# A change to a kernel

A Trainium2 kernel in raw Bass. Each change is traced through the code before it is run; then its result is given, and at the end why.

## The inputs

From the reference program:

~~~python
kernel_name = 'mk_gps_d2_gnn_r32_20c6ea'
~~~

The reference program's inputs, by name, type and shape:

~~~text
x: float32 [3125, 256]
src: int32 [50000]
dst: int32 [50000]
L0_gnn_W1l: float32 [256, 256]
L0_gnn_b1l: float32 [256]
L0_gnn_W1r: float32 [256, 256]
L0_gnn_W2l: float32 [256, 256]
L0_gnn_b2l: float32 [256]
L0_gnn_W2r: float32 [256, 256]
L0_gnn_W3l: float32 [256, 256]
L0_gnn_b3l: float32 [256]
L0_gnn_W3r: float32 [256, 256]
L0_mix_Wqkv: float32 [256, 768]
L0_mix_Wout: float32 [256, 256]
L0_mix_gamma: float32 [256]
L0_ffn_attention_mask: float32 [8, 1, 1, 128]
L0_ffn_wr: float32 [256, 1]
L0_ffn_br: float32 [1]
L0_ffn_w1: float32 [256, 1024]
L0_ffn_b1: float32 [1024]
L0_ffn_w2: float32 [1024, 256]
L0_ffn_b2: float32 [256]
L1_gnn_W: float32 [256, 256]
L1_gnn_att_src: float32 [4, 64]
L1_gnn_att_dst: float32 [4, 64]
L1_gnn_bias: float32 [256]
L1_mix_w_qkv: float32 [256, 768]
L1_mix_b_qkv: float32 [768]
L1_mix_kln_g: float32 [32]
L1_mix_kln_b: float32 [32]
L1_mix_vln_g: float32 [32]
L1_mix_vln_b: float32 [32]
L1_mix_w1: float32 [256, 256]
L1_mix_b1: float32 [256]
L1_mix_w2: float32 [256, 256]
L1_mix_b2: float32 [256]
L1_ffn_sW1: float32 [256, 256]
L1_ffn_sb1: float32 [256]
L1_ffn_sW2: float32 [256, 128]
L1_ffn_sb2: float32 [128]
L1_ffn_sW3: float32 [128, 256]
L1_ffn_sb3: float32 [256]
L1_ffn_eW1: float32 [4, 256, 128]
L1_ffn_eb1: float32 [4, 128]
L1_ffn_eW2: float32 [4, 128, 64]
L1_ffn_eb2: float32 [4, 64]
L1_ffn_eW3: float32 [4, 64, 256]
L1_ffn_eb3: float32 [4, 256]
L1_ffn_gW: float32 [256, 4]
L1_ffn_gb: float32 [4]
~~~

## The kernel

This version passes the check below. Parts that the changes do not touch are left out, as marked.

~~~python
from contextlib import ExitStack
import concourse.bass as bass
from concourse import mybir
F32 = mybir.dt.float32
I32 = mybir.dt.int32
BF16 = mybir.dt.bfloat16
ALU = mybir.AluOpType
ACT = mybir.ActivationFunctionType
AX = mybir.AxisListType
N, D, E = 3125, 256, 50000
P = 125
NB = N // P
# ... lines 13 to 15 left out
U = 4
NG = -(-NT // U)
# ... lines 18 to 24 left out
TB = 4
TOK = TB * P
CHOSEN = max(1, N // 2) - 1
ds = bass.ds
def build(nc, I, out):
    with ExitStack() as ctx:
        def sb(name, shape, dt=F32):
            return ctx.enter_context(nc.sbuf_tensor(name, shape, dt))
        def sem(name):
            return ctx.enter_context(nc.semaphore(name))
        bigk = sb("bigk", [128, NB * D])
        bigv = sb("bigv", [128, NB * D])
# ... lines 37 to 43 left out
        eps = sb("eps", [128, 1])
        ones = sb("ones", [1, P])
# ... lines 46 to 51 left out
        rT = sb("rT", [128, 2, KC * 128])
        st6 = sb("st6", [128, NB, 6])
        mv = sb("mv", [128, NB, 3])
# ... lines 55 to 71 left out
        x1s = sb("x1s", [P, D])
        xls = sb("xls", [P, D])
        lst = sb("lst", [P, 2, 10])
# ... lines 75 to 92 left out
        PS = ctx.enter_context(nc.psum_tensor("PS", [128, 8, 512], F32))
        B = [PS[:, k, :] for k in range(8)]
        psH, psHM, psO = B[1:4]
        psQK, psV = B[4], B[5]
# ... lines 97 to 102 left out
        k_all, v_all, x1_all, q_all = by_block
        xin, h = q_all, x1_all
        xlT = bigk[:, 0:KC * N].rearrange("p (c n) -> p c n", c=KC)
        def blk(t, b):
            return t[:, ds(b, 1), :].rearrange("p a d -> p (a d)")
# ... lines 108 to 110 left out
        junk = bigv[0:P, N:2 * N]
        junk2 = bigv[0:P, 2 * N:2 * N + P]
# ... lines 113 to 127 left out
        Wkv = part(wA, at, KC, 2 * D)
# ... lines 129 to 134 left out
        gbk = bigv[0:P, 0:4 * D].rearrange("p (a d) -> p a d", a=2)
        kvn = bigv[0:P, 1024:1536]
        sq = bigv[0:P, 1536:2048]
        hs = bigv[0:P, 2048:2048 + D + 8]
        gbias = bigv[0:P, 2320:2320 + D]
# ... lines 140 to 146 stand in the diff
        wself = bigv[0:P, 5280:5280 + 4 * NB].rearrange("p (b h) -> p b h", b=NB)
        ss = bigv[0:P, 5380:5412]
        mx4 = bigv[0:P, 5412:5416]
        kx = bigv[0:4, 5416:5417]
        dg4 = bigv[0:4, 5420:5424]
        bmean = bigv[0:1, 5424:5440]
        gbr = bigv[0:1, 5440:5444]
        gl, gx, gr2, ga, gp = [bigv[0:P, 5444 + k * 4 * NB:5444 + (k + 1) * 4 * NB].rearrange("p (b h) -> p b h", b=NB) for k in range(5)]
        g1 = bigv[0:P, 5944:5944 + NB].rearrange("p (b h) -> p b h", b=NB)
# ... lines 156 to 163 left out
        sW1, sW2, sW3 = take(KC, D), take(KC, 128), take(1, D)
        eW1, eW2, eW3 = take(4, KC, 128), take(4, 64), take(4, D)
        gW, sb1, sb2, eb1, eb2 = take(KC, 4), take(KC), take(1), take(4), take(4)
        gT = bigq[:, 0:KC * TOK].rearrange("p (m n) -> p m n", m=KC)
        ffh = [bigq[:, k * TOK:(k + 1) * TOK] for k in range(11)]
# ... lines 169 to 174 left out
        wst = bigv[:, 3200:3200 + 6 * KC * D].rearrange("p (m c d) -> p m c d", m=6, c=KC)
# ... lines 176 to 205 left out
        s_gat = sem("s_gat")
# ... lines 207 to 225 left out
        s_w5 = sem("s_w5")
        s_w6 = sem("s_w6")
        s_a8 = sem("s_a8")
        s_x2 = sem("s_x2")
        s_x2sd = sem("s_x2sd")
        s_x2T = sem("s_x2T")
        s_x2Te = sem("s_x2Te")
        s_hkv = sem("s_hkv")
        s_hs = sem("s_hs")
# ... lines 235 to 240 stand in the diff
        s_pv = sem("s_pv")
        s_kvd = sem("s_kvd")
        s_k4 = sem("s_k4")
        s_k4p = sem("s_k4p")
# ... lines 245 to 255 left out
        s_m = sem("s_m")
        s_msd = sem("s_msd")
        s_mxT = sem("s_mxT")
        s_mxTe = sem("s_mxTe")
        s_mg = sem("s_mg")
        s_mge = sem("s_mge")
        s_gx = sem("s_gx")
        s_gxe = sem("s_gxe")
        s_e1 = sem("s_e1")
# ... lines 265 to 270 stand in the diff
        s_qx = sem("s_qx")
        s_km = sem("s_km")
        s_kmT = sem("s_kmT")
        s_kmB = sem("s_kmB")
# ... lines 275 to 296 left out
        def group_range(eng, b):
            return [eng.value_load(qrun[0:1, k, ds(b, 1)], min_val=k, max_val=NB * NG) for k in range(2)]
        def layer(eng, body):
            body(0, True, False, False)
            body(1, True, True, False)
            with eng.Fori(2, NB) as b:
                body(b, True, True, True)
            body(NB, False, True, True)
# ... lines 305 to 310 stand in the diff
                begin(b)
                with eng.If(q1 > q0):
                    with eng.Fori(q0, q1) as q:
                        step(b, q, b, q + 1)
                step(b, q1, None if last else b + 1, q1)
                end(b)
            with eng.Fori(0, NB - 1) as b:
                body(b, False)
            body(NB - 1, True)
        def ring(q, u):
            return ds(q % RG * U + u, 1)
        @block.sync
        def _(sp):
            sp.wait_ge(s_pad, 2)
            for a, e in enumerate((I["src"], I["dst"])):
# ... lines 326 to 328 left out
            for g in range(5):
                sp.dma_start(xin[0:P, 5 * g:5 * g + 5, :], I["x"].rearrange("(b p) d -> p b d", p=P)[:, 5 * g:5 * g + 5, :]).then_inc(s_x[g], 16)
            for k in range(3):
                sp.dma_start(wst[:, k, :, :], I[f"L0_gnn_W{k+1}l"].rearrange("(c p) d -> p c d", p=128)).then_inc(s_w, 16)
                sp.dma_start(wst[:, 3 + k, :, :], I[f"L0_gnn_W{k+1}r"].rearrange("(c p) d -> p c d", p=128)).then_inc(s_w, 16)
                sp.dma_start(bl[:, k, :], I[f"L0_gnn_b{k+1}l"].rearrange("(a d) -> a d", a=1)).then_inc(s_w, 16)
            sp.dma_start(Wqkv[:, :, :], I["L0_mix_Wqkv"].rearrange("(c p) d -> p c d", p=128)).then_inc(s_mixw, 16)
            sp.dma_start(Wout[:, :, :], I["L0_mix_Wout"].rearrange("(c p) d -> p c d", p=128)).then_inc(s_mixw, 16)
            sp.dma_start(gamma[:, :], I["L0_mix_gamma"].rearrange("(a d) -> a d", a=1).broadcast_to((P, D))).then_inc(s_mixw, 16)
            sp.dma_start(wr[:, :], I["L0_ffn_wr"].rearrange("(c p) o -> p (c o)", p=128), allow_slow_non_contiguous=True).then_inc(s_mixw, 16)
            sp.dma_start(br[:, :], I["L0_ffn_br"].rearrange("(a d) -> a d", a=1).broadcast_to((P, 1))).then_inc(s_mixw, 16)
            sp.dma_start(w1[:, :, :], I["L0_ffn_w1"].rearrange("(c p) d -> p c d", p=128)).then_inc(s_fw, 16)
            sp.dma_start(w2[:, :, :], I["L0_ffn_w2"].rearrange("(c p) d -> p c d", p=128)).then_inc(s_fw, 16)
            sp.dma_start(b1c[:, :], I["L0_ffn_b1"].rearrange("(c p) -> p c", p=128), allow_slow_non_contiguous=True).then_inc(s_fw, 16)
            sp.dma_start(b2r[:, :], I["L0_ffn_b2"].rearrange("(a d) -> a d", a=1)).then_inc(s_fw, 16)
# ... lines 344 to 346 left out
            for L in L4:
# ... lines 348 to 354 left out
                def results(b):
                    if L < 2:
# ... lines 357 to 359 left out
                        sp.sem_inc(s_hfree, 1)
                    else:
                        sp.wait_ge(s_ln, b * 12 + 1)
                        sp.dma_start(xs[:, :], I["x"][ds(b * P, P), :]).then_inc(s_xs, 16)
                own_rows(0)
                with sp.Fori(0, NB - 1) as b:
# ... lines 366 to 368 left out
            row = lambda t: t.rearrange("(a d) -> a d", a=1)
            sp.wait_ge(s_rw, NB)
            sp.wait_ge(s_a8, 1)
            sp.dma_start(Wg[:, :, 0:D], I["L1_gnn_W"].rearrange("(c p) d -> p c d", p=128)).then_inc(s_w4, 16)
            for a, w in enumerate((I["L1_gnn_att_src"], I["L1_gnn_att_dst"])):
# ... lines 374 to 376 left out
            wq = I["L1_mix_w_qkv"].rearrange("(c p) (h t e) -> c t p h e", p=128, t=3, e=32)
            for c in range(KC):
                for t in range(3):
                    to = Wq[:, c, :] if t == 0 else Wkv[:, c, (t - 1) * D:t * D]
                    sp.dma_start(to.rearrange("p (h e) -> p h e", h=8), wq[c, t]).then_inc(s_w4, 16)
            sp.dma_start(m1[:, :, :], I["L1_mix_w1"].rearrange("(c p) d -> p c d", p=128)).then_inc(s_w4, 16)
            sp.dma_start(m2[:, :, :], I["L1_mix_w2"].rearrange("(c p) d -> p c d", p=128)).then_inc(s_w4, 16)
            sp.dma_start(b1m[:, :], I["L1_mix_b1"].rearrange("(c p) -> p c", p=128), allow_slow_non_contiguous=True).then_inc(s_w4, 16)
            sp.wait_ge(s_rank, 4 * NB)
            for a, n in enumerate(("g", "b")):
                for k, t in enumerate(("kln", "vln")):
                    sp.dma_start(gbk[:, a, k * D:(k + 1) * D].rearrange("p (h e) -> p h e", h=8),
                                 I[f"L1_mix_{t}_{n}"].rearrange("(a b e) -> a b e", a=1, b=1).broadcast_to((P, 8, 32))).then_inc(s_w5, 16)
            bs = I["L1_mix_b_qkv"].rearrange("(a h t e) -> t a h e", a=1, t=3, e=32)
            for t in range(3):
                to = bq if t == 0 else bkv[:, (t - 1) * D:t * D]
# ... lines 393 to 400 stand in the diff
            sp.dma_start(sW2, I["L1_ffn_sW2"].rearrange("(c p) d -> p c d", p=128)).then_inc(s_w6, 16)
            sp.dma_start(sW3[:, 0, :], I["L1_ffn_sW3"]).then_inc(s_w6, 16)
            for k in range(4):
                sp.dma_start(eW1[:, k, :, :], I["L1_ffn_eW1"][k].rearrange("(c p) d -> p c d", p=128)).then_inc(s_w6, 16)
            sp.dma_start(eW2, I["L1_ffn_eW2"].rearrange("k p d -> p k d")).then_inc(s_w6, 16)
            sp.dma_start(eW3[0:64, :, :], I["L1_ffn_eW3"].rearrange("k p d -> p k d")).then_inc(s_w6, 16)
            sp.dma_start(gW, I["L1_ffn_gW"].rearrange("(c p) d -> p c d", p=128), allow_slow_non_contiguous=True).then_inc(s_w6, 16)
            sp.dma_start(sb1, I["L1_ffn_sb1"].rearrange("(c p) -> p c", p=128), allow_slow_non_contiguous=True).then_inc(s_w6, 16)
            sp.dma_start(sb2, I["L1_ffn_sb2"].rearrange("(p c) -> p c", c=1), allow_slow_non_contiguous=True).then_inc(s_w6, 16)
            sp.dma_start(eb1, I["L1_ffn_eb1"].rearrange("k p -> p k"), allow_slow_non_contiguous=True).then_inc(s_w6, 16)
            sp.dma_start(eb2[0:64, :], I["L1_ffn_eb2"].rearrange("k p -> p k"), allow_slow_non_contiguous=True).then_inc(s_w6, 16)
            with sp.Fori(0, NB) as b:
                sp.wait_ge(s_hs, b + 1)
                sp.dma_start(gtab[ds(b * P, P), :], hs[:, 0:GW]).then_inc(s_gst, 16)
                sp.wait_ge(s_gst, (b + 1) * 16)
                sp.sem_inc(s_hfree, 1)
            sp.wait_ge(s_gst, NB * 16)
            with sp.Fori(0, NB) as b:
# ... lines 419 to 425 stand in the diff
        def _(pool):
            pool.memset(ident[:, :], 1.0).then_inc(s_id, 1)
            pool.memset(G[:, :, D:GW], 1.0).then_inc(s_id, 1)
            pool.memset(idx[:, :], 0).then_inc(s_id, 1)
            pool.iota(bigv[:, 0:N].bitcast(I32), pattern=[[1, N]], base=0, channel_multiplier=0).then_inc(s_id, 1)
# ... lines 431 to 433 left out
            pool.memset(ones[:, :], 1.0).then_inc(s_id, 1)
            pool.memset(eps[:, :], EPS).then_inc(s_id, 1)
# ... lines 436 to 447 left out
            pool.affine_select(out=triu[:, :], in_=triu[:, :], compare_op=ALU.is_gt, fill=0.0,
                               base=0, pattern=[[1, P]], channel_multiplier=-1).then_inc(s_id, 1)
            pool.wait_ge(s_qe, 2)
            for L in range(4):
# ... lines 452 to 458 stand in the diff
                if L == 0:
                    pool.wait_ge(s_tab0, 5 * 16)
                elif L == 3:
                    pool.wait_ge(s_gst, NB * 16)
                else:
                    pool.wait_ge(s_sto, L * NB * 16)
                groups = pool.value_load(qrun[0:1, 1, NB - 1:NB], min_val=1, max_val=NB * NG)
                def gathers(q, slot):
                    pool.tensor_copy(idxc[:, slot:slot + U], idx[:, ds(q % NG * U, U)]).then_inc(s_ic[L], 1)
                    pool.wait_ge(s_ic[L], q + 1)
                    pool.wait_ge(s_free[L], q + 1)
                    for u in range(U):
                        if not isinstance(q, int):
                            pool.wait_ge(s_gath[L][u], q * 16)
                            pool.sem_inc(s_landed[L], 1)
# ... lines 474 to 476 left out
                with pool.Fori(1, groups, RG) as q:
                    for k in range(RG):
                        gathers(q + k, (k + 1) % RG * U)
                for u in range(LAG):
                    pool.wait_ge(s_gath[L][u], ((groups + (RG - 2)) // RG * RG + 1) * 16)
                    pool.sem_inc(s_landed[L], 1)
                pool.sem_inc(s_gdone, 1)
        @block.vector
        def _(dve):
# ... lines 486 to 488 left out
            dve.tensor_copy(iota[:, :], bigv[:, 0:N].bitcast(I32)).then_inc(s_cnt, 1)
# ... lines 490 to 668 left out
            for i in range(NB):
                dve.tensor_tensor_reduce(junk[:, P * i:P * i + P], wrow[:, P * i:P * i + P], ident[0:P, 0:P], 1.0, 0.0, ALU.mult, ALU.add, wcol[:, i:i + 1]).then_inc(s_wc, 1)
            dve.wait_ge(s_wc, NB + 1)
            for i in range(NB):
                lo, hi = P * i, P * i + P
                if i:
                    dve.wait_ge(s_rank, 4 * i - 1)
                    dve.tensor_scalar(junk[:, 0:lo], wrow[:, 0:lo], wcol[:, i:i + 1], 0.0, ALU.is_ge, ALU.add, accum_out=cnt[:, i, 0:1]).then_inc(s_rank, 1)
                if i < NB - 1:
                    dve.tensor_scalar(junk[:, hi:N], wrow[:, hi:N], wcol[:, i:i + 1], 0.0, ALU.is_gt, ALU.add, accum_out=cnt[:, i, 1:2]).then_inc(s_rank, 1)
                dve.scalar_tensor_tensor(out=junk[:, lo:hi], in0=wrow[:, lo:hi], scalar=wcol[:, i:i + 1], in1=tril[:, :], op0=ALU.is_ge, op1=ALU.mult, accum_out=cnt[:, i, 2:3]).then_inc(s_rank, 1)
                dve.scalar_tensor_tensor(out=junk2, in0=wrow[:, lo:hi], scalar=wcol[:, i:i + 1], in1=triu[:, :], op0=ALU.is_gt, op1=ALU.mult, accum_out=cnt[:, i, 3:4]).then_inc(s_rank, 1)
            nr = 4 * NB - 2
            dve.wait_ge(s_rank, nr)
            dve.tensor_reduce(sel[:, :], cnt[:, :, :], AX.X, ALU.add).then_inc(s_rank, 1)
# ... lines 684 to 686 left out
            for k, (to, bank) in enumerate(((WgT, 0), (WqT, 2))):
                dve.tensor_copy(to, B[bank][:, :].rearrange("p (c o) -> p c o", c=KC)).then_inc(s_pv, 1)
            groups = lambda t, n: t.rearrange("p (g e) -> p g e", g=n)
            dve.wait_ge(s_w5, 12 * 16)
            for k, (t, mean, n) in enumerate(((Wkv.rearrange("p c d -> p (c d)"), cmean, 32), (bkv, bmean, 16))):
                dve.tensor_reduce(mean, groups(t, n), AX.X, ALU.add).then_inc(s_pv, 1)
                dve.wait_ge(s_pv, 3 + 3 * k)
                dve.tensor_scalar(mean, mean, 1.0 / 32, None, ALU.mult).then_inc(s_pv, 1)
                dve.wait_ge(s_pv, 4 + 3 * k)
                dve.tensor_tensor(groups(t, n), groups(t, n), mean.rearrange("p (g e) -> p g e", e=1).broadcast_to((t.shape[0], n, 32)), ALU.subtract).then_inc(s_pv, 1)
            dve.wait_ge(s_pt, 3)
            dve.tensor_copy(Wg[:, :, D:D + 8], B[4][:, 0:16].rearrange("p (c h) -> p c h", c=KC)).then_inc(s_pv, 1)
# ... lines 699 to 706 stand in the diff
                dve.wait_ge(s_x2, n + 2)
                dve.nop(nofuse=True)
                dve.bn_aggr(lst[:, 0, 6:8], lst[:, 0, 0:6]).then_inc(s_x2, 1)
# ... lines 710 to 725 stand in the diff
            dve.tensor_reduce(mx4, asd[:, :, 0:4].rearrange("p b h -> p h b"), AX.X, ALU.max).then_inc(s_k4, 1)
            dve.wait_ge(s_k4p, 1)
            dve.tensor_copy(WqpT, B[0][:, :].rearrange("p (c o) -> p c o", c=KC)).then_inc(s_k4, 1)
            dve.tensor_copy(bqp, B[5][:, 0:KC]).then_inc(s_k4, 1)
            dve.wait_ge(s_k4, 4)
            for c in range(KC):
                dve.tensor_tensor(WqpT[:, c, c * 128:c * 128 + 128], WqpT[:, c, c * 128:c * 128 + 128], ident[:, :], ALU.add).then_inc(s_k4, 1)
            dve.wait_ge(s_k4p, 2)
            dve.tensor_reduce(kx, B[7][0:4, 0:P], AX.X, ALU.max).then_inc(s_k4, 1)
            dve.wait_ge(s_k4, 8)
            dve.tensor_scalar(dg4, ident[0:4, 0:4], kx, None, ALU.mult).then_inc(s_k4, 1)
            dve.wait_ge(s_k4p, 3)
            dve.tensor_copy(Wpp, B[2][:, :].rearrange("p (c o) -> p c o", c=KC)).then_inc(s_k4, 1)
            dve.tensor_tensor(bpp, B[5][:, 4:4 + KC], b1m, ALU.add).then_inc(s_k4, 1)
# ... lines 740 to 743 left out
            dve.tensor_tensor(top, asd[:, :, 4:8], mx4.rearrange("p (b h) -> p b h", b=1).broadcast_to((P, NB, 4)), ALU.add).then_inc(s_k4, 1)
            dve.tensor_copy(tab8[:, :, 0:4], asd[:, :, 4:8]).then_inc(s_k4, 1)
            dve.tensor_tensor(wself, asd[:, :, 0:4], asd[:, :, 4:8], ALU.add).then_inc(s_k4, 1)
            dve.wait_ge(s_k4, 13)
            dve.scalar_tensor_tensor(out=top, in0=top, scalar=0.2, in1=top, op0=ALU.mult, op1=ALU.max).then_inc(s_k4, 1)
            dve.wait_ge(s_k4, 15)
            dve.scalar_tensor_tensor(out=wself, in0=wself, scalar=0.2, in1=wself, op0=ALU.mult, op1=ALU.max).then_inc(s_k4, 1)
            dve.wait_ge(s_k4, 17)
            dve.tensor_tensor(wself, wself, top, ALU.subtract).then_inc(s_k4, 1)
            dve.tensor_copy(identh[:, :], ident[:, :]).then_inc(s_k4, 1)
            for k in range(3):
                dve.tensor_copy(tabh[:, k, :, :], tab8 if k == 0 else tabr).then_inc(s_k4, 1)
                if k < 2:
                    dve.wait_ge(s_k4, 20 + 2 * k)
                    dve.tensor_tensor(tabr, tab8 if k == 0 else tabr, tabh[:, k, :, :], ALU.subtract).then_inc(s_k4, 1)
# ... lines 759 to 776 left out
            def weights(b, q, nb, nq):
# ... lines 778 to 782 left out
                X = PS[:, ds(4 + n % 2, 1), 0:8 * U].rearrange("p a (u h) -> p (a u) h", u=U)
                dve.wait_ge(s_landed[3], q * U + U)
                dve.wait_ge(s_psx, n + 1)
                dve.tensor_tensor(ez[:, :, :], X[:, :, 0:4], G[:, rows4, D:GW], ALU.add).then_inc(s_z, 1)
                dve.wait_ge(s_z, n * 5 + 1)
                dve.scalar_tensor_tensor(out=ez[:, :, :], in0=ez[:, :, :], scalar=0.2, in1=ez[:, :, :], op0=ALU.mult, op1=ALU.max).then_inc(s_z, 1)
                dve.wait_ge(s_z, n * 5 + 2)
                dve.tensor_tensor(ez[:, :, :], ez[:, :, :], X[:, :, 4:8], ALU.subtract).then_inc(s_z, 1)
                dve.wait_ge(s_z, n * 5 + 3)
                dve.tensor_scalar(ez[:, :, :], ez[:, :, :], 0.0, None, ALU.min).then_inc(s_z, 1)
                for u in range(U):
                    dve.wait_ge(s_mm[3], n * U + u + 1)
                    dve.tensor_scalar(oh[:, u, :], iota[:, ds(b * P, P)], dstf[:, ds(q % NG * U + u, 1)], None, ALU.is_equal).then_inc(s_oh[3], 1)
                dve.wait_ge(s_ew, n + 2)
                dve.tensor_tensor(w[:, :, 0:D].rearrange("p u (h f) -> p u h f", h=4), G[:, rows4, 0:D].rearrange("p u (h f) -> p u h f", h=4),
                                  w[:, :, D:GW].rearrange("p u (h f) -> p u h f", f=1).broadcast_to((128, U, 4, 64)), ALU.mult).then_inc(s_z, 1)
            heads4 = lambda t: t.rearrange("p (h f) -> p h f", h=4)
            wide4 = lambda t: t.rearrange("p (h f) -> p h f", f=1).broadcast_to((P, 4, 64))
            def finish(b):
                n = b * 7 + 11
                ws = blk(wself, b)
                S = PS[0:P, ds(b % 2, 1), :].rearrange("p a n -> p (a n)")
                dve.wait_ge(s_hin, (3 * NB + b + 1) * 16)
                dve.tensor_tensor(heads4(ty[:, :]), heads4(st[0:P, 0, :]), wide4(ws), ALU.mult).then_inc(s_gat, 1)
                dve.wait_ge(s_sum, 3 * NB + b + 1)
                dve.tensor_tensor(rs8[:, 0:4], S[:, D:GW], ws, ALU.add).then_inc(s_gat, 1)
                dve.wait_ge(s_gat, n + 2)
                dve.reciprocal(rs8[:, 4:8], rs8[:, 0:4]).then_inc(s_gat, 1)
                dve.tensor_tensor(ty[:, :], ty[:, :], S[:, 0:D], ALU.add).then_inc(s_gat, 1)
                dve.wait_ge(s_gat, n + 4)
                dve.tensor_tensor(heads4(ty[:, :]), heads4(ty[:, :]), wide4(rs8[:, 4:8]), ALU.mult).then_inc(s_gat, 1)
                dve.wait_ge(s_gat, n + 5)
# ... lines 815 to 835 stand in the diff
            dve.wait_ge(s_gxe, 1)
            dve.tensor_reduce(g1, gx, AX.X, ALU.add).then_inc(s_gx, 1)
            dve.wait_ge(s_gx, 3)
            dve.reciprocal(g1, g1).then_inc(s_gx, 1)
            dve.wait_ge(s_gx, 4)
            dve.tensor_tensor(gx, gx, wide(g1), ALU.mult).then_inc(s_gx, 1)
# ... lines 842 to 844 left out
            for i in range(4):
                for j in range(4):
                    if i != j:
# ... lines 848 to 850 left out
                        dve.tensor_tensor(gr2[:, :, i:i + 1], gr2[:, :, i:i + 1], ga[:, :, 0:1], ALU.add).then_inc(s_gx, 1)
                        n += 2
                        dve.wait_ge(s_gx, n)
            dve.tensor_reduce(g1, gx, AX.X, ALU.max).then_inc(s_gx, 1)
            dve.wait_ge(s_gx, n + 1)
            dve.tensor_tensor(gp, gx, wide(g1), ALU.subtract).then_inc(s_gx, 1)
            dve.wait_ge(s_gxe, 2)
            dve.scalar_tensor_tensor(out=gp, in0=gr2, scalar=2.0, in1=gp, op0=ALU.is_lt, op1=ALU.mult).then_inc(s_gx, 1)
            dve.wait_ge(s_gx, n + 3)
            dve.tensor_reduce(g1, gp, AX.X, ALU.add).then_inc(s_gx, 1)
            dve.wait_ge(s_gx, n + 4)
            dve.reciprocal(g1, g1).then_inc(s_gx, 1)
# ... lines 863 to 877 stand in the diff
                act.wait_ge(s_mv, 5 * g + 5)
                act.wait_ge(s_id, 7)
                act.activation(mv[0:P, 5 * g:5 * g + 5, 2], mv[0:P, 5 * g:5 * g + 5, 1], ACT.Sqrt, bias=eps[0:P, :]).then_inc(s_sd, 1)
            for L in L4:
                if L == 0:
                    act.sem_inc(s_hfree, 1)
                    act.sem_inc(s_ho, 1)
                    act.sem_inc(s_kvc, 2)
                if L == 2:
                    act.sem_inc(s_qTe, 1)
                def body(b, sums, rows_, after):
                    if rows_:
                        t = b - 1
                        if L == 2:
                            act.wait_ge(s_qTe, t + 1)
                            act.activation(qsm[:, :], blk(q_all, t), ACT.Copy).then_inc(s_qs, 1)
# ... lines 894 to 897 left out
                        act.activation(rT[:, :, 0:KC * P], psHM[:, :].rearrange("p (a n) -> p a n", a=2)[:, :, 0:KC * P], ACT.Copy).then_inc(s_he, 1)
                        if L == 2:
                            act.wait_ge(s_qT, t + 1)
                            act.activation(qT[:, :], psV[:, 0:KC * P], ACT.Copy).then_inc(s_qTe, 1)
                    if after:
# ... lines 903 to 906 left out
                        if L == 2:
                            for k in range(2):
                                act.wait_ge(s_ln, t * 12 + 3 + 7 * k)
                                act.activation(lst[:, k, 8:9], lst[:, k, 7:8], ACT.Sqrt, bias=eps[0:P, :]).then_inc(s_lna, 1)
                            act.wait_ge(s_xlT, t + 1)
                            act.activation(xlT[:, :, ds(t * P, P)], psA[:, 0:KC * P].rearrange("p (c n) -> p c n", c=KC), ACT.Copy).then_inc(s_xlTe, 1)
                            act.wait_ge(s_rw, t + 1)
                            act.activation(wrow[:, ds(t * P, P)], psC[0:P, 0:P], ACT.Identity, bias=br[:, :]).then_inc(s_wrow, 1)
                    if rows_:
                        t = b - 1
                        if L < 2:
                            act.wait_ge(s_omm, L * NB + t + 1)
                            act.wait_ge(s_hfree, L * NB + t + 1)
                            act.activation(ho[0:P, :], psO[0:P, 0:D], ACT.Relu).then_inc(s_ho, 1)
                        if L == 0:
                            act.wait_ge(s_qkv, t + 1)
                            act.activation(blk(k_all, t), psV[0:P, 0:D], ACT.Copy).then_inc(s_kvc, 1)
                            act.activation(blk(v_all, t), psV[0:P, D:2 * D], ACT.Copy).then_inc(s_kvc, 1)
                layer(act, body)
            act.sem_inc(s_ge, 4)
            act.sem_inc(s_yw, TB)
            act.wait_ge(s_fw, 4 * 16)
            act.wait_ge(s_gdone, 3)
            def ffn(g, blocks):
                for m in range(HC):
                    act.wait_ge(s_st1, g * HC + m + 1)
                    act.activation(hT[:, m, 0:blocks * P], B[m % 4][:, 0:blocks * P], ACT.Gelu_apprx_tanh, bias=b1c[:, m:m + 1]).then_inc(s_ge, 1)
                act.wait_ge(s_wc, NB + 1)
                act.wait_ge(s_st2, g + 1)
                for k in range(blocks):
                    act.activation(blk(yw, g * TB + k), B[4 + k][0:P, 0:D], ACT.Identity, scale=wcol[:, ds(g * TB + k, 1)]).then_inc(s_yw, 1)
            with act.Fori(0, NB // TB) as g:
                ffn(g, TB)
            ffn(NB // TB, NB % TB)
# ... lines 941 to 960 stand in the diff
                for m in range(KC):
                    act.wait_ge(s_p1, g * KC + m + 1)
                    act.activation(gT[:, m, 0:blocks * P], B[m][:, 0:blocks * P], ACT.Gelu, bias=bpp[:, m:m + 1]).then_inc(s_p1e, 1)
            with act.Fori(0, NB // TB) as g:
                mix(g, TB)
            mix(NB // TB, NB % TB)
# ... lines 967 to 969 left out
            def weights(b, q, nb, nq):
                n = q + b
                act.wait_ge(s_z, n * 5 + 4)
                act.activation(wh[:, ds(n % 2 * U, U), D:GW], ez[:, :, :], ACT.Exp).then_inc(s_ew, 1)
                if nb is not None:
                    prepare(nb, nq)
                if nb is b:
                    act.wait_ge(s_z, n * 5 + 5)
                    act.sem_inc(s_free[3], 1)
# ... lines 979 to 989 stand in the diff
                act.activation(blk(gl, b), psO[0:P, 0:4], ACT.Copy).then_inc(s_mge, 1)
# ... lines 991 to 1004 stand in the diff
        @block.tensor
        def _(pe):
            pe.wait_ge(s_id, 14)
            pe.wait_ge(s_row, 1)
# ... lines 1009 to 1028 left out
            for L in L4:
                pe.sem_inc(s_mm[L], U - 1)
                pe.sem_inc(s_free[L], RG)
                if L == 0:
                    pe.sem_inc(s_hT, 1)
                    pe.sem_inc(s_mean, 4)
# ... lines 1035 to 1053 left out
                def add(b, q, first):
# ... lines 1055 to 1134 left out
            def ffn(g, blocks):
                n = blocks * P
                for m in range(HC):
                    pe.wait_ge(s_ge, g * HC + m + 1)
                    for c in range(KC):
                        x = pe.matmul(B[m % 4][:, 0:n], w1[:, c, m * 128:m * 128 + 128], xlT[:, c, ds(g * TOK, n)], start=(c == 0), stop=(c == KC - 1))
                    x.then_inc(s_st1, 1)
                for k in range(blocks):
                    pe.wait_ge(s_yw, g * TB + k + 1)
                    pe.matmul(B[4 + k][0:P, 0:D], ones[:, :], b2r[:, :], start=True, stop=False)
# ... lines 1145 to 1149 left out
            with pe.Fori(0, NB // TB) as g:
                ffn(g, TB)
            ffn(NB // TB, NB % TB)
            pe.wait_ge(s_yw, NB + TB)
            pe.wait_ge(s_w4, 18 * 16)
            for k, (w, bank) in enumerate(((Wg, 0), (Wq, 2))):
                for i in range(KC):
                    for j in range(KC):
                        m = pe.transpose(B[bank][:, j * D + i * 128:j * D + i * 128 + 128], w[:, i, j * 128:j * 128 + 128], ident[:, :])
                m.then_inc(s_pt, 1)
            pe.wait_ge(s_pv, 1)
            pe.wait_ge(s_w5, 12 * 16)
            for i in range(KC):
                for j in range(KC):
                    pe.matmul(B[4][:, i * 8:i * 8 + 8], WgT[:, j, i * 128:i * 128 + 128], A8[:, j, :], start=(j == 0), stop=(j == KC - 1))
            for c in range(KC):
                m = pe.matmul(B[5][:, c:c + 1], bq[:, c * 128:c * 128 + 128], ones[:, 0:1], start=True, stop=True)
            m.then_inc(s_pt, 1)
            pe.wait_ge(s_pv, 10)
# ... lines 1169 to 1191 stand in the diff
                pe.matmul(B[0][:, c * D:c * D + D], bd[:, c, :], WqT[:, c, :], start=True, stop=True)
                m = pe.matmul(B[5][:, c:c + 1], bd[:, c, :], bqc[:, c:c + 1], start=True, stop=True)
            m.then_inc(s_k4p, 1)
            pe.wait_ge(s_k4, 3)
            pe.transpose(B[7][0:4, 0:P], mx4, ident[0:P, 0:P]).then_inc(s_k4p, 1)
# ... lines 1197 to 1206 left out
            pe.sem_inc(s_p1e, 2)
            pe.sem_inc(s_p2x, TB)
            def mix(g, blocks):
                n = blocks * P
                for m in range(KC):
                    pe.wait_ge(s_p1e, g * KC + m + 1)
                    for c in range(KC):
                        x = pe.matmul(B[m][:, 0:n], Wpp[:, c, m * 128:m * 128 + 128], xlT[:, c, ds(g * TOK, n)], start=(c == 0), stop=(c == KC - 1))
                    x.then_inc(s_p1, 1)
                pe.wait_ge(s_p1e, g * KC + 4)
                for k in range(blocks):
                    pe.wait_ge(s_p2x, g * TB + k + 1)
                    pe.matmul(B[4 + k][0:P, 0:D], ones[:, :], b2m, start=True, stop=False)
# ... lines 1220 to 1225 left out
            pe.sem_inc(s_mm[3], U)
            pe.sem_inc(s_free[3], RG)
# ... lines 1228 to 1233 left out
            def spread(b, q):
                n = q + b
                pe.wait_ge(s_ohTe, n + 1)
                for u in range(U):
                    for k in range(3):
                        m = pe.matmul(PS[:, ds(4 + n % 2, 1), 8 * u:8 * u + 8].rearrange("p a h -> p (a h)"),
                                      ohT[:, u * ET:u * ET + ET], tabh[:, k, ds(b, 1), :].rearrange("p a h -> p (a h)"), start=(k == 0), stop=(k == 2))
                m.then_inc(s_psx, 1)
            def edges(b, q, nb, nq):
                n = q + b
                S = PS[0:P, ds(b % 2, 1), 0:GW].rearrange("p a n -> p (a n)")
# ... lines 1245 to 1248 left out
                for u in range(U):
                    pe.matmul(S, oh[:, u, :], wh[:, ds(n % 2 * U + u, 1), :].rearrange("p a d -> p (a d)"), start=False, stop=False, skip_group_check=True).then_inc(s_mm[3], 1)
            def begin(b):
                pe.wait_ge(s_gat, b * 7 + 1)
                pe.matmul(PS[0:P, ds(b % 2, 1), 0:GW].rearrange("p a n -> p (a n)"), zrow[:, 0:P], zrow[:, 0:GW], start=True, stop=False, skip_group_check=True)
            def end(b):
                pe.matmul(PS[0:P, ds(b % 2, 1), 0:GW].rearrange("p a n -> p (a n)"), zrow[:, 0:P], zrow[:, 0:GW], start=False, stop=True, skip_group_check=True).then_inc(s_sum, 1)
            pe.wait_ge(s_k4, 24)
            prepare(0, 0)
# ... lines 1258 to 1279 stand in the diff
                            m = pe.matmul(to[:, 0:n], w, xlT[:, c, ds(g * TOK, n)], start=(c == 0), stop=(c == KC - 1))
                    elif k == 6:
                        for c in range(KC):
                            m = pe.matmul(to[:, 0:n], sW2[:, c, :], ffh[c][:, 0:n], start=(c == 0), stop=(c == KC - 1))
# ... lines 1284 to 1299 stand in the diff
_INS = (["x", "src", "dst"] + [f"L0_gnn_{n}" for k in (1, 2, 3) for n in (f"W{k}l", f"b{k}l", f"W{k}r")]
        + [f"L0_mix_{n}" for n in "Wqkv Wout gamma".split()] + [f"L0_ffn_{n}" for n in "wr br w1 b1 w2 b2".split()]
        + [f"L1_gnn_{n}" for n in "W att_src att_dst bias".split()]
        + [f"L1_mix_{n}" for n in "w_qkv b_qkv kln_g kln_b vln_g vln_b w1 b1 w2 b2".split()]
        + [f"L1_ffn_{n}" for n in "sW1 sb1 sW2 sb2 sW3 sb3 eW1 eb1 eW2 eb2 eW3 eb3 gW gb".split()])
# ... lines 1305 to 1319 left out
~~~

## The check

Each version is built for the chip and then run in the instruction-level simulator with its race detector on. The run must end, and the outputs must be finite and agree with the reference within bounds. A version can fail by a data race, a semaphore race, a deadlock, NaN or inf, wrong values, a read of memory that it has not written, or a refusal by the build. The simulator fills memory that was never written with NaN and refuses most reads of bytes that still belong to an earlier tile. The race detector takes semaphore waits and drains, with what follows from them, as order. Queue order serves between TensorE's matmuls and transposes, except in the row-tile case below; on another engine it does not order a compute instruction's write after an earlier compute instruction's read, whatever the distance. It also counts as data races, when nothing orders them, two engines on one PSUM bank and 32-partition quadrant, reads included; two matmuls from different row tiles of one tiling mode into one bank and quadrant; and two Pool instructions in which different Q7 cores both read or both write the same 16 partitions, the cores being counted from each operand's start partition. A wait on an engine's compute instruction covers its earlier compute instructions. Most reads of SBUF or PSUM bytes last written under another tensor's name are refused, padding included.

## Change 1, to the kernel above

~~~diff
--- before.py
+++ after.py
@@ -140,7 +140,7 @@
         bkv = bigv[0:1, 2576:2576 + 2 * D]
         bq = bigv[0:1, 3088:3088 + D]
         b2m = bigv[0:1, 3344:3344 + D]
-        b3 = bigv[0:1, 3600:3600 + 5 * D]
+        b3 = bigv[0:P, 3600:3600 + 5 * D]
         asd = bigv[0:P, 4880:4880 + 8 * NB].rearrange("p (b h) -> p b h", b=NB)
         tab8 = bigv[0:P, 5080:5080 + 8 * NB].rearrange("p (b h) -> p b h", b=NB)
         tabr = bigv[0:P, 6000:6000 + 8 * NB].rearrange("p (b h) -> p b h", b=NB)
@@ -235,6 +235,7 @@
         s_kvsd = sem("s_kvsd")
         s_hsa = sem("s_hsa")
         s_kvg = sem("s_kvg")
+        s_kvn = sem("s_kvn")
         s_kva = sem("s_kva")
         s_gst = sem("s_gst")
         s_pt = sem("s_pt")
@@ -265,6 +266,7 @@
         s_e2 = sem("s_e2")
         s_tm = sem("s_tm")
         s_acc = sem("s_acc")
+        s_b3 = sem("s_b3")
         s_mix0 = sem("s_mix0")
         s_qkv = sem("s_qkv")
         s_kvc = sem("s_kvc")
@@ -305,6 +307,8 @@
             body(NB + 1, False, False, True)
         def sums_of(L, b):
             return PS[0:P, ds((L * NB + b) % 2, 1), 0:D + 1].rearrange("p a n -> p (a n)")
+        def kv_of(b):
+            return PS[0:P, ds(4 + b % 2, 1), :].rearrange("p a n -> p (a n)")
         def stream(eng, begin, step, end):
             def body(b, last):
                 q0, q1 = [eng.value_load(qrun[0:1, 0, ds(b + k, 1)], min_val=0, max_val=NB * NG) for k in range(2)]
@@ -393,8 +397,8 @@
                 sp.dma_start(to.rearrange("p (h e) -> p h e", h=8), bs[t]).then_inc(s_w5, 16)
             sp.dma_start(gbias, row(I["L1_gnn_bias"]).broadcast_to((P, D))).then_inc(s_w5, 16)
             sp.dma_start(b2m, row(I["L1_mix_b2"])).then_inc(s_w5, 16)
-            sp.dma_start(b3[:, 0:D], row(I["L1_ffn_sb3"])).then_inc(s_w5, 16)
-            sp.dma_start(b3[:, D:5 * D], I["L1_ffn_eb3"].rearrange("(a e) d -> a (e d)", a=1)).then_inc(s_w5, 16)
+            sp.dma_start(b3[:, 0:D], row(I["L1_ffn_sb3"]).broadcast_to((P, D))).then_inc(s_w5, 16)
+            sp.dma_start(b3[:, D:5 * D], I["L1_ffn_eb3"].rearrange("(a e) d -> a (e d)", a=1).broadcast_to((P, 4 * D))).then_inc(s_w5, 16)
             sp.dma_start(gbr, row(I["L1_ffn_gb"])).then_inc(s_w5, 16)
             sp.wait_ge(s_st2, NB // TB + 1)
             sp.dma_start(sW1, I["L1_ffn_sW1"].rearrange("(c p) d -> p c d", p=128)).then_inc(s_w6, 16)
@@ -419,7 +423,7 @@
                 sp.wait_ge(s_gat, b * 7 + 5)
                 sp.dma_start(st[0:P, 0, :], gtab[ds(b * P, P), 0:D]).then_inc(s_hin, 16)
             with sp.Fori(0, NB) as b:
-                sp.wait_ge(s_acc, b * 5 + 6)
+                sp.wait_ge(s_acc, b * 5 + 11)
                 sp.dma_start(out[ds(b * P, P), :], blk(x1_all, b)).then_inc(s_out, 16)
             sp.wait_ge(s_out, NB * 16)
         @block.gpsimd
@@ -452,7 +456,7 @@
                 if L == 3:
                     pool.wait_ge(s_w5, 12 * 16)
                     with pool.Fori(0, NB) as b:
-                        pool.wait_ge(s_x2, b * 9 + 9)
+                        pool.wait_ge(s_kvn, b * 3 + 7)
                         pool.tensor_tensor(kvn, kvn, gbk[:, 0, :], ALU.mult).then_inc(s_kvg, 1)
                         pool.wait_ge(s_kvg, b * 2 + 1)
                         pool.tensor_tensor(kvn, kvn, gbk[:, 1, :], ALU.add).then_inc(s_kvg, 1)
@@ -699,8 +703,10 @@
             dve.tensor_copy(bqc, B[5][:, 0:KC]).then_inc(s_pv, 1)
             dve.wait_ge(s_yw, NB + TB)
             dve.wait_ge(s_rank, 4 * NB)
-            with dve.Fori(0, NB) as b:
-                n = b * 9
+            def rows_in(b):
+                n = b * 6
+                if not isinstance(b, int):
+                    dve.wait_ge(s_x2, n)
                 dve.scalar_tensor_tensor(out=x1s[:, :], in0=blk(yw, b), scalar=sel[:, ds(b, 1)], in1=blk(x1_all, b), op0=ALU.mult, op1=ALU.add).then_inc(s_x2, 1)
                 dve.wait_ge(s_x2, n + 1)
                 dve.bn_stats(lst[:, 0, 0:6], x1s[:, :]).then_inc(s_x2, 1)
@@ -710,16 +716,23 @@
                 dve.wait_ge(s_x2sd, b + 1)
                 dve.reciprocal(lst[:, 0, 9:10], lst[:, 0, 8:9]).then_inc(s_x2, 1)
                 dve.wait_ge(s_x2, n + 4)
+                dve.wait_ge(s_x2T, b + 1)
                 dve.tensor_scalar(xls[:, :], x1s[:, :], lst[:, 0, 6:7], lst[:, 0, 9:10], ALU.subtract, ALU.mult).then_inc(s_x2, 1)
                 dve.wait_ge(s_x2, n + 5)
                 dve.tensor_tensor(blk(x1_all, b), x1s[:, :], xls[:, :], ALU.add).then_inc(s_x2, 1)
+            def normed(b):
                 dve.wait_ge(s_kvsd, b * 2 + 1)
-                dve.tensor_reduce(ss[:, 0:16], groups(sq, 16), AX.X, ALU.add).then_inc(s_x2, 1)
+                dve.tensor_reduce(ss[:, 0:16], groups(sq, 16), AX.X, ALU.add).then_inc(s_kvn, 1)
                 dve.wait_ge(s_kvsd, b * 2 + 2)
-                dve.reciprocal(ss[:, 16:32], ss[:, 16:32]).then_inc(s_x2, 1)
-                dve.wait_ge(s_x2, n + 8)
+                dve.reciprocal(ss[:, 16:32], ss[:, 16:32]).then_inc(s_kvn, 1)
+                dve.wait_ge(s_kvn, b * 3 + 6)
                 dve.wait_ge(s_kva, b + 1)
-                dve.tensor_tensor(groups(kvn, 16), groups(psV[0:P, :], 16), ss[:, 16:32].rearrange("p (g e) -> p g e", e=1).broadcast_to((P, 16, 32)), ALU.mult).then_inc(s_x2, 1)
+                dve.tensor_tensor(groups(kvn, 16), groups(kv_of(b), 16), ss[:, 16:32].rearrange("p (g e) -> p g e", e=1).broadcast_to((P, 16, 32)), ALU.mult).then_inc(s_kvn, 1)
+            rows_in(0)
+            with dve.Fori(1, NB) as b:
+                rows_in(b)
+                normed(b - 1)
+            normed(NB - 1)
             dve.wait_ge(s_kvd, 1)
             for c in range(KC):
                 dve.scalar_tensor_tensor(out=bd[:, c, :], in0=psC[:, c * 128:c * 128 + 128], scalar=1.0 / N, in1=bdm[:, :], op0=ALU.mult, op1=ALU.mult).then_inc(s_k4, 1)
@@ -815,21 +828,21 @@
                 dve.tensor_tensor(ty[:, :], ty[:, :], gbias, ALU.add).then_inc(s_gat, 1)
                 dve.wait_ge(s_gat, n + 6)
                 dve.scalar_tensor_tensor(out=blk(x1_all, b), in0=ty[:, :], scalar=0.0, in1=blk(x1_all, b), op0=ALU.max, op1=ALU.add).then_inc(s_gat, 1)
+                dve.wait_ge(s_gat, n + 7)
+                dve.bn_stats(st6[0:P, ds(b, 1), :].rearrange("p a k -> p (a k)"), blk(x1_all, b)).then_inc(s_m, 1)
             prepare(0, 0)
             stream(dve, lambda b: None, weights, finish)
-            dve.wait_ge(s_gat, NB * 7 + 11)
+            dve.wait_ge(s_m, NB)
+            for b in range(NB):
+                dve.bn_aggr(mv[0:P, b, 0:2], st6[0:P, b, :]).then_inc(s_m, 1)
+            dve.wait_ge(s_msd, 1)
+            dve.reciprocal(mv[0:P, :, 2], mv[0:P, :, 2]).then_inc(s_m, 1)
+            dve.wait_ge(s_m, 2 * NB + 1)
             with dve.Fori(0, NB) as b:
-                dve.bn_stats(lst[:, 0, 0:6], blk(x1_all, b)).then_inc(s_m, 1)
-                dve.wait_ge(s_m, b * 4 + 1)
-                dve.nop(nofuse=True)
-                dve.bn_aggr(lst[:, 0, 6:8], lst[:, 0, 0:6]).then_inc(s_m, 1)
-                dve.wait_ge(s_msd, b + 1)
-                dve.reciprocal(lst[:, 0, 9:10], lst[:, 0, 8:9]).then_inc(s_m, 1)
-                dve.wait_ge(s_m, b * 4 + 3)
-                dve.wait_ge(s_mxTe, b * 2 + 1)
-                dve.tensor_scalar(xls[:, :], blk(x1_all, b), lst[:, 0, 6:7], lst[:, 0, 9:10], ALU.subtract, ALU.mult).then_inc(s_m, 1)
+                dve.wait_ge(s_mxT, b + 1)
+                dve.tensor_scalar(xls[:, :], blk(x1_all, b), mv[0:P, ds(b, 1), 0:1].rearrange("p a k -> p (a k)"), mv[0:P, ds(b, 1), 2:3].rearrange("p a k -> p (a k)"), ALU.subtract, ALU.mult).then_inc(s_m, 1)
             wide = lambda t: t.broadcast_to((P, NB, 4))
-            dve.wait_ge(s_mge, NB)
+            dve.wait_ge(s_mge, NB + 1)
             dve.tensor_reduce(g1, gl, AX.X, ALU.max).then_inc(s_gx, 1)
             dve.wait_ge(s_gx, 1)
             dve.tensor_tensor(gx, gl, wide(g1), ALU.subtract).then_inc(s_gx, 1)
@@ -863,15 +876,21 @@
             dve.wait_ge(s_gx, n + 5)
             dve.tensor_tensor(gp, gp, wide(g1), ALU.mult).then_inc(s_gx, 1)
             dve.wait_ge(s_gx, n + 6)
-            def experts(b):
+            with dve.Fori(0, NB) as b:
                 x = blk(x1_all, b)
+                dve.tensor_tensor(x, x, b3[:, 0:D], ALU.add).then_inc(s_b3, 1)
+                for k in range(4):
+                    dve.wait_ge(s_b3, b * 5 + k + 1)
+                    dve.scalar_tensor_tensor(out=x, in0=b3[:, (k + 1) * D:(k + 2) * D], scalar=gp[:, ds(b, 1), k:k + 1].rearrange("p a h -> p (a h)"), in1=x, op0=ALU.mult, op1=ALU.add).then_inc(s_b3, 1)
+            dve.wait_ge(s_b3, 5 * NB)
+            with dve.Fori(0, NB) as b:
+                x = blk(x1_all, b)
+                bank = lambda e: PS[0:P, ds(2 + b % 2 * 3 + e, 1), :].rearrange("p a n -> p (a n)")
                 dve.wait_ge(s_tm, b + 1)
-                dve.tensor_tensor(x, x, B[6][0:P, 0:D], ALU.add).then_inc(s_acc, 1)
+                dve.tensor_tensor(x, x, bank(2)[:, 0:D], ALU.add).then_inc(s_acc, 1)
                 for k in range(4):
-                    dve.wait_ge(s_acc, b * 5 + k + 2)
-                    dve.scalar_tensor_tensor(out=x, in0=B[4 + k // 2][0:P, k % 2 * D:k % 2 * D + D], scalar=gp[:, ds(b, 1), k:k + 1].rearrange("p a h -> p (a h)"), in1=x, op0=ALU.mult, op1=ALU.add).then_inc(s_acc, 1)
-            with dve.Fori(0, NB) as b:
-                experts(b)
+                    dve.wait_ge(s_acc, b * 5 + k + 7)
+                    dve.scalar_tensor_tensor(out=x, in0=bank(k // 2)[:, k % 2 * D:k % 2 * D + D], scalar=gp[:, ds(b, 1), k:k + 1].rearrange("p a h -> p (a h)"), in1=x, op0=ALU.mult, op1=ALU.add).then_inc(s_acc, 1)
         @block.scalar
         def _(act):
             for g in range(5):
@@ -941,20 +960,31 @@
             xT = lambda b: xlT[:, :, ds(b * P, P)]
             two = lambda t: t[:, 0:KC * P].rearrange("p (c n) -> p c n", c=KC)
             act.wait_ge(s_w5, 12 * 16)
-            with act.Fori(0, NB) as b:
-                act.wait_ge(s_x2, b * 9 + 3)
+            def rows_in(b):
+                act.wait_ge(s_x2, b * 6 + 3)
                 act.activation(lst[:, 0, 8:9], lst[:, 0, 7:8], ACT.Sqrt, bias=eps[0:P, :]).then_inc(s_x2sd, 1)
-                act.wait_ge(s_x2T, b + 1)
+                act.wait_ge(s_x2T, b + 2)
                 act.activation(rT[:, 0, 0:KC * P], psH[:, 0:KC * P], ACT.Copy).then_inc(s_x2Te, 1)
                 act.activation(xT(b), two(psH), ACT.Copy).then_inc(s_x2Te, 1)
+            def normed(b):
+                act.wait_ge(s_hkv, b * 2 + 2)
+                act.activation(sq, kv_of(b), ACT.Square).then_inc(s_kvsd, 1)
+                act.wait_ge(s_kvn, b * 3 + 5)
+                act.activation(ss[:, 16:32], ss[:, 0:16], ACT.Sqrt, scale=1.0 / 32, bias=eps[0:P, :]).then_inc(s_kvsd, 1)
+            def table_rows(b):
                 act.wait_ge(s_hkv, b * 2 + 1)
                 act.wait_ge(s_hfree, 2 * NB + b + 1)
                 act.activation(hs, psO[0:P, 0:D + 8], ACT.Copy).then_inc(s_hs, 1)
                 act.activation(blk(asd, b), psO[0:P, D:D + 8], ACT.Copy).then_inc(s_hsa, 1)
-                act.wait_ge(s_hkv, b * 2 + 2)
-                act.activation(sq, psV[0:P, :], ACT.Square).then_inc(s_kvsd, 1)
-                act.wait_ge(s_x2, b * 9 + 7)
-                act.activation(ss[:, 16:32], ss[:, 0:16], ACT.Sqrt, scale=1.0 / 32, bias=eps[0:P, :]).then_inc(s_kvsd, 1)
+            act.activation(ss[:, 0:1], eps[0:P, :], ACT.Sqrt).then_inc(s_x2Te, 1)
+            act.wait_ge(s_x2Te, 1)
+            rows_in(0)
+            table_rows(0)
+            with act.Fori(1, NB) as b:
+                rows_in(b)
+                normed(b - 1)
+                table_rows(b)
+            normed(NB - 1)
             act.wait_ge(s_k4, 18)
             act.activation(wself, wself, ACT.Exp).then_inc(s_k4x, 1)
             def mix(g, blocks):
@@ -979,11 +1009,10 @@
             act.activation(rs8[:, 0:1], eps[0:P, :], ACT.Exp).then_inc(s_ew, 1)
             prepare(0, 0)
             stream(act, lambda b: None, weights, lambda b: None)
-            act.sem_inc(s_mxTe, 1)
+            act.wait_ge(s_m, 2 * NB)
+            act.activation(mv[0:P, :, 2], mv[0:P, :, 1], ACT.Sqrt, bias=eps[0:P, :]).then_inc(s_msd, 1)
             with act.Fori(0, NB) as b:
-                act.wait_ge(s_m, b * 4 + 2)
-                act.activation(lst[:, 0, 8:9], lst[:, 0, 7:8], ACT.Sqrt, bias=eps[0:P, :]).then_inc(s_msd, 1)
-                act.wait_ge(s_mxT, b + 1)
+                act.wait_ge(s_mxT, b + 2)
                 act.activation(rT[:, 0, 0:KC * P], psH[:, 0:KC * P], ACT.Copy).then_inc(s_mxTe, 1)
                 act.activation(xT(b), two(psH), ACT.Copy).then_inc(s_mxTe, 1)
                 act.wait_ge(s_mg, b + 1)
@@ -991,14 +1020,14 @@
             for k, (t, n) in enumerate(((gx, 2), (gp, 32))):
                 act.wait_ge(s_gx, n)
                 act.activation(t, t, ACT.Exp).then_inc(s_gxe, 1)
-            act.sem_inc(s_e2, 4)
+            act.sem_inc(s_e2, 2)
             def experts(g, blocks):
                 n = blocks * P
                 bias = [sb1[:, 0:1], sb1[:, 1:2]] + [eb1[:, k:k + 1] for k in range(4)] + [sb2[:, 0:1]] + [eb2[0:64, k:k + 1] for k in range(4)]
                 for k in range(11):
                     rows_ = 64 if k >= 7 else 128
                     act.wait_ge(s_e1, g * 11 + k + 1)
-                    act.activation(ffh[k][0:rows_, 0:n], B[k % 4][0:rows_, 0:n], ACT.Relu, bias=bias[k]).then_inc(s_e2, 1)
+                    act.activation(ffh[k][0:rows_, 0:n], B[k % 2][0:rows_, 0:n], ACT.Relu, bias=bias[k]).then_inc(s_e2, 1)
             with act.Fori(0, NB // TB) as g:
                 experts(g, TB)
             experts(NB // TB, NB % TB)
@@ -1169,23 +1198,32 @@
             pe.sem_inc(s_hsa, 1)
             pe.sem_inc(s_kva, 1)
             pe.matmul(psC[:, 0:D], zrow[:, 0:128], zrow[:, 0:D], start=True, stop=False, skip_group_check=True)
-            with pe.Fori(0, NB) as b:
-                pe.wait_ge(s_x2, b * 9 + 5)
+            pe.sem_inc(s_x2T, 1)
+            pe.sem_inc(s_kvn, 4)
+            def rows_in(b):
+                pe.wait_ge(s_x2, b * 6 + 5)
                 for c in range(KC):
                     m = pe.transpose(psH[:, c * P:c * P + P], xls[:, c * 128:c * 128 + 128], ident[0:P, 0:P])
                 m.then_inc(s_x2T, 1)
-                pe.wait_ge(s_x2Te, b * 2 + 2)
+                pe.wait_ge(s_x2Te, b * 2 + 3)
                 pe.wait_ge(s_hsa, b + 1)
                 for c in range(KC):
                     m = pe.matmul(psO[0:P, 0:D + 8], rT[:, 0, c * P:c * P + P], Wg[:, c, :], start=(c == 0), stop=(c == KC - 1))
                 m.then_inc(s_hkv, 1)
+                pe.wait_ge(s_kvn, b * 3 + 1)
                 for c in range(KC):
-                    pe.matmul(psV[0:P, :], rT[:, 0, c * P:c * P + P], Wkv[:, c, :], start=(c == 0), stop=False)
-                pe.matmul(psV[0:P, :], ones[:, :], bkv, start=False, stop=True).then_inc(s_hkv, 1)
+                    pe.matmul(kv_of(b), rT[:, 0, c * P:c * P + P], Wkv[:, c, :], start=(c == 0), stop=False)
+                pe.matmul(kv_of(b), ones[:, :], bkv, start=False, stop=True).then_inc(s_hkv, 1)
+            def kv_sum(b):
                 pe.wait_ge(s_kvg, b * 2 + 2)
                 for c in range(KC):
                     m = pe.matmul(psC[:, c * 128:c * 128 + 128], kvn[:, c * 128:c * 128 + 128], kvn[:, D + c * 128:D + c * 128 + 128], start=False, stop=False, skip_group_check=True)
                 m.then_inc(s_kva, 1)
+            rows_in(0)
+            with pe.Fori(1, NB) as b:
+                rows_in(b)
+                kv_sum(b - 1)
+            kv_sum(NB - 1)
             pe.matmul(psC[:, 0:D], zrow[:, 0:128], zrow[:, 0:D], start=False, stop=True, skip_group_check=True).then_inc(s_kvd, 1)
             pe.wait_ge(s_k4, 2)
             for c in range(KC):
@@ -1258,22 +1296,25 @@
             spread(0, 0)
             stream(pe, begin, edges, end)
             pe.wait_ge(s_w6, 14 * 16)
+            pe.sem_inc(s_mxT, 1)
+            pe.sem_inc(s_mge, 1)
             with pe.Fori(0, NB) as b:
-                pe.wait_ge(s_m, b * 4 + 4)
+                pe.wait_ge(s_m, 2 * NB + 2 + b)
                 for c in range(KC):
                     m = pe.transpose(psH[:, c * P:c * P + P], xls[:, c * 128:c * 128 + 128], ident[0:P, 0:P])
                 m.then_inc(s_mxT, 1)
-                pe.wait_ge(s_mxTe, b * 2 + 3)
+                pe.wait_ge(s_mxTe, b * 2 + 2)
+                pe.wait_ge(s_mge, b + 1)
                 for c in range(KC):
                     pe.matmul(psO[0:P, 0:4], rT[:, 0, c * P:c * P + P], gW[:, c, :], start=(c == 0), stop=False)
                 pe.matmul(psO[0:P, 0:4], ones[:, :], gbr, start=False, stop=True).then_inc(s_mg, 1)
-            pe.wait_ge(s_mge, NB)
-            pe.sem_inc(s_acc, 1)
+            pe.wait_ge(s_mge, NB + 1)
+            pe.sem_inc(s_acc, 6)
             def experts(g, blocks):
                 n = blocks * P
                 for k in range(11):
-                    to = B[k % 4]
-                    pe.wait_ge(s_e2, g * 11 + (k + 2 if k < 3 else k + 1))
+                    to = B[k % 2]
+                    pe.wait_ge(s_e2, g * 11 + k + (k > 1) + (k < 2) * (2 - k))
                     if k < 6:
                         for c in range(KC):
                             w = sW1[:, c, k * 128:k * 128 + 128] if k < 2 else eW1[:, k - 2, c, :]
@@ -1284,16 +1325,13 @@
                     else:
                         m = pe.matmul(to[0:64, 0:n], eW2[:, k - 7, :], ffh[k - 5][:, 0:n], start=True, stop=True)
                     m.then_inc(s_e1, 1)
-                pe.wait_ge(s_e2, g * 11 + 15)
+                pe.wait_ge(s_e2, g * 11 + 13)
                 for k in range(blocks):
-                    b = g * TB + k
-                    pe.wait_ge(s_acc, b * 5 + 1)
-                    for e in range(2):
-                        pe.matmul(B[4 + e][0:P, :], ones[:, :], b3[:, (1 + 2 * e) * D:(3 + 2 * e) * D], start=True, stop=False, skip_group_check=True)
-                        for i in range(2):
-                            pe.matmul(B[4 + e][0:P, i * D:i * D + D], ffh[7 + 2 * e + i][0:64, k * P:k * P + P], eW3[0:64, 2 * e + i, :], start=False, stop=(i == 1), skip_group_check=True)
-                    pe.matmul(B[6][0:P, 0:D], ones[:, :], b3[:, 0:D], start=True, stop=False)
-                    pe.matmul(B[6][0:P, 0:D], ffh[6][:, k * P:k * P + P], sW3[:, 0, :], start=False, stop=True).then_inc(s_tm, 1)
+                    pe.wait_ge(s_acc, (g * TB + k) * 5 + 1)
+                    bank = 2 + k % 2 * 3
+                    for e in range(4):
+                        pe.matmul(B[bank + e // 2][0:P, e % 2 * D:e % 2 * D + D], ffh[7 + e][0:64, k * P:k * P + P], eW3[0:64, e, :], start=True, stop=True)
+                    pe.matmul(B[bank + 2][0:P, 0:D], ffh[6][:, k * P:k * P + P], sW3[:, 0, :], start=True, stop=True).then_inc(s_tm, 1)
             with pe.Fori(0, NB // TB) as g:
                 experts(g, TB)
             experts(NB // TB, NB % TB)
~~~

### Trace

1. Hunks in order.
- `b3` widens to `P` partitions of `bigv`.
- New `s_kvn`, `s_b3`.
- `kv_of(b)`: PSUM bank 4 + b%2.
- SP: `b3` loads broadcast; output wait on `s_acc` becomes b*5+11.
- Pool waits `s_kvn` b*3+7.
- DVE layer-1 loop splits into `rows_in`, `normed`; `s_x2` counts 6 per block; new wait on `s_x2T`.
- DVE `bn_stats` moves into `finish` (`st6`, `mv`, `s_m`, `s_msd`, `s_mxT`, `s_mge`).
- DVE adds `b3` terms to `x1_all`; expert banks 2+3(b%2)+e.
- ACT splits into `rows_in`, `normed`, `table_rows`; a dummy Sqrt writes `ss[:, 0:1]`.
- ACT: one Sqrt over `mv`; `s_mxT` b+2; seed of `s_mxTe` removed.
- ACT: `s_e2` seed 2, banks `k % 2`.
- PE: seeds `s_x2T` 1, `s_kvn` 4; `rows_in`, `kv_sum`.
- PE: seeds `s_mxT` 1, `s_mge` 1, `s_acc` 6; new `s_e2` formula.
- PE: bias matmuls dropped, output banks alternate.

2. `b3`. Columns 3600:4880 end where `asd` starts. The wider write covers partitions 0:125, also used by `junk` (3125:6250). SP issues it after `sp.wait_ge(s_rank, 4 * NB)`, which follows the last `junk` write. DVE reads it long after `dve.wait_ge(s_w5, 12 * 16)`. The count of `s_w5` DMAs stays 4+3+5 = 12. Closed.

3. `s_kvn` counts. Seed 4, three increments per `normed(j)`: reduce 3j+5, reciprocal 3j+6, multiply 3j+7. ACT waits 3j+5, DVE 3j+6, Pool 3j+7: all agree. The seed is on PE's queue ahead of the matmuls that `normed(0)` depends on through `s_hkv`. PE overwrites `kv_of(b)` after `s_kvn >= b*3+1`; for b=2 that is 7, the multiply of `normed(0)`, last reader of bank 4. For b=24 it is 73 = 3·22+7. ACT's Square of that bank precedes it through `s_kvsd`. For b=0,1 the banks held the DVE reads counted on `s_pv`, and `pe.wait_ge(s_pv, 10)` covers them.

4. `xls`, `psH`, `rT`, `psO`. `s_x2T` is b+2 after transposes b. DVE writes `xls` after `s_x2T >= b+1`, transposes b-1: closed. PE transposes b wait `s_x2 >= 6b+5`, and PE waited `s_x2Te >= 2(b-1)+3` in the trip before, covering both ACT reads of `psH`. ACT rewrites `rT` after `s_x2T >= b+2`; PE queue order puts the matmuls b-1 before those transposes. `psO` waits `s_hsa >= b+1`, `table_rows(b-1)`. DVE's `x1s` rewrite waits `s_x2 >= 6b`.

5. `sq`, `ss`, `kvn`. ACT's Square j+1 rewrites `sq`, read by DVE's reduce j; ACT waited `s_kvn >= 3j+5`. ACT's Sqrt j+1 writes `ss[:, 16:32]` after 3j+8, a later DVE instruction than multiply j. DVE's reduce j+1 rewrites `ss[:, 0:16]` after its wait on `s_kvsd >= 2j+2`. `kvn` rewrite waits `s_kva >= j+1`, `kv_sum(j-1)`. Is there a cycle? PE `rows_in(b)` needs DVE `rows_in(b)` and `normed(b-2)`; `kv_sum(b-1)` needs Pool b-1, hence DVE `normed(b-1)`, hence ACT `normed(b-1)`, which follows ACT `rows_in(b)`, needing transposes b. No cycle.

6. The dummy Sqrt writes `ss[:, 0:1]`, `bigv` column 5380. That lies inside `junk` (3125:6250), slice i=18 (2250:2375 relative), and DVE writes `junk[:, hi:N]` and `junk[:, 0:lo]` through the whole rank loop. What orders ACT's write after these? `act.wait_ge(s_w5, 12 * 16)` precedes it, and those DMAs issue after `s_rank >= 4*NB`. That chain closes it. `wst` and the loads at 3600:4880 and 5440 do not touch it later. `act.wait_ge(s_x2Te, 1)` completes it before DVE's reduce. `eps` is covered by `s_id` 7.

7. Gate stage. `bn_stats` b follows `s_gat >= n+7`, the last write of block b. `s_m` reaches 25, then 50 after `bn_aggr`, 51 after the reciprocal, 52+b per `xls` write; PE waits 2·25+2+b. The removed `dve.wait_ge(s_gat, NB*7+11)` is replaced by the per-block wait. The removed `nop` sat before `bn_aggr`; the Trainium skill does not say that one is required; an unrolled wait precedes the first `bn_aggr`. `psH` reuse is covered by `s_mxTe >= 2b` from the previous trip, `psO` by `s_mge >= b+1`. The seed on `s_mge` precedes all ACT increments via `s_mg`. First use of banks 1 and 3: PE waits `s_m >= 52`, after every `finish` read of bank 1.

8. First expert stage, `s_e2`. Seed 2, so ACT's Relu k of group g brings it to 11g+k+3. PE waits: k=0 → 11g+2, k=1 → 11g+2, k≥2 → 11g+k+1, which is Relu k-2, the last reader of `B[k % 2]`. Bank reuse holds for k≥2; for k=0,1 the wait 11g+13 of the previous group covers all eleven. Inputs: k=6 reads `ffh[0..1]`, wait 11g+7 is Relu 4; k=7 reads `ffh[2]`; k=10 reads `ffh[5]`, wait Relu 8. All covered. ACT's rewrite of `ffh` in g+1 follows `s_e1`, after PE's reads.

9. Seed race on `s_e2`: ACT issues the seed before its own Relus; single source, closed.

10. Output banks and `s_acc`. Seed 6; block b adds bring 5b+7 … 5b+11. DVE waits b*5+k+7, SP b*5+11: agree. PE block b waits 5b+1, which is the last add of block b-2 (5(b-2)+11). PE's bank is `2 + k % 2 * 3` with b = 4g+k, so k%2 = b%2, matching DVE; b=24 is k=0, banks 2–4. Block b-1 reads the other triple. Banks 2–4 and 5–7 are disjoint from banks 0,1 of the first stage. Two `start=True` matmuls share a bank at disjoint columns; the Trainium skill page "PSUM — Partial Sum Buffer" states that `first_mm` clears bits, not data, and nothing accumulates here, so both halves survive. Those matmuls read partitions 0:64, the bank+2 matmul 0:128, into a different bank.

11. Earlier users of banks 2–7 before block 0: bank 3 by `s_mge >= NB+1`; banks 4,5 by `weights` reads and the rest by DVE or ACT instructions that precede `s_m >= 52` and `s_e2`. Closed.

12. `b3` loop on DVE. Block b's first add writes `x1_all[b]`, last read by the gate `tensor_scalar`; `dve.wait_ge(s_gx, n+6)` on a later DVE instruction covers it, and also `gp`. Each step waits b*5+k+1. `dve.wait_ge(s_b3, 5*NB)` precedes the accumulation. Sum: x + sb3 + Σ gp·eb3 + shared + Σ gp·expert, equal to the former value up to rounding. Operands start at partition 0, one PSUM input at most.

13. `lst[:, 0, 8:9]`: ACT Sqrt b waits `s_x2 >= 6b+3`, later than reciprocal b-1. `st6`, `mv` were last used in the opening layer norm, far upstream on the same semaphore chains. `s_acc` seed: DVE's first add follows `s_tm`, issued after the seed.

14. Weighing. No certain fault appears. Register use in the new loops and lines 699–706 and 1245–1248 partly left out cannot be judged. The riskiest new access is the PSUM triple reuse, closed by `pe.wait_ge(s_acc, (g * TB + k) * 5 + 1)` with seed 6, then the dummy write into `junk` bytes, closed by `act.wait_ge(s_w5, 12 * 16)`. The forecast is a pass.

Verdict before the run: it passes the check (chance of passing: 62 in 100).

### Result

The version passed the check.

## Why change 1 passed

A near version failed with a data race:

~~~text
RaceCondition: Single-core race (core 0)
WRITE(x1s) without proper synchronization with prior op READ(x1s) which is DVE instruction #2467, but this WRITE is only synchronized with DVE instructions through #2466.
Prior Instruction I-2977 : DVE TensorTensor wait:S[s_x2]>=5 out=[dt.float32@bigx_set:[[6400, 125], [1, 256]]] in=[dt.float32@x1s_set:[[256, 125], [1, 256]], dt.float32@xls_set:[[256, 125], [1, 256]]] op=AluOpType.add  update:S[s_x2]++1
[cut]
~~~

From that version to this one:

~~~diff
--- before.py
+++ after.py
@@ -706,4 +706,6 @@
             def rows_in(b):
                 n = b * 6
+                if not isinstance(b, int):
+                    dve.wait_ge(s_x2, n)
                 dve.scalar_tensor_tensor(out=x1s[:, :], in0=blk(yw, b), scalar=sel[:, ds(b, 1)], in1=blk(x1_all, b), op0=ALU.mult, op1=ALU.add).then_inc(s_x2, 1)
                 dve.wait_ge(s_x2, n + 1)
~~~

The weakest spot is the reuse of `x1s` on VectorE. `rows_in` ends with `dve.tensor_tensor(blk(x1_all, b), x1s[:, :], xls[:, :], ALU.add)`, which reads `x1s`, and the next `rows_in` opens with a `scalar_tensor_tensor` that writes it. The deciding rule comes from the check's statement, and the message applies it: outside TensorE, queue order does not order a compute instruction's write after an earlier compute instruction's read.

Before the change, `dve.wait_ge(s_x2, n + 8)` waited on the reciprocal issued after that add and so covered it. The split moved this wait into `normed`, onto `s_kvn`. For b ≥ 2, `normed(b - 2)` runs between the two calls, and its `dve.wait_ge(s_kvn, b * 3 + 6)` still covers the add. `rows_in(1)` follows `rows_in(0)` directly, so there only `dve.wait_ge(s_x2, n)` closes it: n = 6, the sixth increment of block 0, which is the add.

The near version lacks that wait. Its message names the reader I-2977 with `wait:S[s_x2]>=5`, so block 0, and the write is synchronized only through #2466, one short of #2467.

The Trainium skill page "VectorE: DVE Perf Modes" reports stale same-engine reads after writes and does not say the same of a write after a read. This pair was not run on a chip.

The trace in hindsight. Step 4 held the deciding line, "DVE's `x1s` rewrite waits `s_x2 >= 6b`". It did not note that the wait replaces the removed `n + 8` wait, nor that only b = 1 depends on it, and step 14 ranked two other accesses as riskier. Step 14 is wrong to count lines 699–706 as left out, since all eight stand in the diff; of the lines it names, only 1245–1248 are left out. Step 6 rested on left-out lines for the hundredth `s_rank` increment, step 11 for the earlier users of banks 2, 6 and 7, and step 13 for the last use of `st6` and `mv`. The pass settles, for the build and simulator only, the doubts on registers, the left-out lines and the removed `nop`.

To carry over. When a loop body on one engine is split and software-pipelined, list the write-after-read pairs that each moved wait used to cover, and run the peeled first call against the first loop trip, where the moved part is absent.
